# A change to a kernel

A Trainium2 kernel in raw Bass. Each change is traced through the code before it is run; then its result is given, and at the end why.

## The inputs

From the reference program:

~~~python
kernel_name = 'mk_hybrid_d2_jaxref_r8_a70ec0'
~~~

The reference program's inputs, by name, type and shape:

~~~text
L0_attn_a_hidden_states: float32 [8, 256, 256]
L0_attn_a_Wq: float32 [256, 256]
L0_attn_a_Wk: float32 [256, 256]
L0_attn_a_Wv: float32 [256, 256]
L0_attn_a_Wo: float32 [256, 256]
L0_attn_b_Wq: float32 [256, 256]
L0_attn_b_bq: float32 [256]
L0_attn_b_Wk: float32 [256, 256]
L0_attn_b_bk: float32 [256]
L0_attn_b_Wv: float32 [256, 256]
L0_attn_b_bv: float32 [256]
L0_attn_b_Wo: float32 [256, 256]
L0_attn_b_bo: float32 [256]
L0_ffn_weight: float32 [256, 256]
L0_ffn_scale_weight: float32 [256]
L0_ffn_bias: float32 [256]
L1_attn_a_qkv_w: float32 [768, 256]
L1_attn_a_qkv_norm_w: float32 [256]
L1_attn_a_proj_w: float32 [256, 256]
L1_attn_a_proj_norm_w: float32 [256]
L1_attn_a_norm_w: float32 [256]
L1_attn_a_s: float32 [16]
L1_attn_b_Wq: float32 [256, 256]
L1_attn_b_Wk: float32 [256, 256]
L1_attn_b_Wv: float32 [256, 256]
L1_attn_b_Wo: float32 [256, 256]
L1_attn_b_bo: float32 [256]
L1_attn_b_lq1: float32 [8]
L1_attn_b_lq2: float32 [8]
L1_attn_b_lk1: float32 [8]
L1_attn_b_lk2: float32 [8]
L1_ffn_W1: float32 [1024, 256]
L1_ffn_W2: float32 [256, 1024]
L1_ffn_W3: float32 [1024, 256]
~~~

## The kernel

This version passes the check below. Parts that the changes do not touch are left out, as marked.

~~~python
from contextlib import ExitStack
import concourse.bass as bass
from concourse import mybir
F32 = mybir.dt.float32
F32R = mybir.dt.float32r
ALU = mybir.AluOpType
ACT = mybir.ActivationFunctionType
AX = mybir.AxisListType
P = 128
B = 8
S = 256
C = 256
CT = C // P
TT = S // P
HID = 1024
HT = HID // P
# ... lines 17 to 23 left out
GROUP = 4
GROUPS = S // GROUP
BLOCKS = 8
# ... lines 27 to 33 left out
ROUNDS = 8
# ... lines 35 to 46 left out
def increments(st):
    n = dict(stats=TT, meanvar=TT, vareps=1, rstd=1, xn=TT, xT=1, xh=1, xl=1, y=1, xres=1)
    if st.name == "ret1":
        n.update(rstd_sq=1, ms2=1, ms2e=1, r2=1, rr=1, xh=CT)
    if st.name in ("ffn0", "attn_b0", "attn_b1"):
        n.update(xbias=1)
    if st.kind == "ffn1":
        n.update(y=0, up=HT // 2, silu=HT // 2, hid=HT // 2, hh=HT // 2, hl=HT // 2, down=HT // 2, xres=TT)
    if st.kind in ("narrow", "wide"):
        n.update(qp=1, kp=1, vp=1, qh=1, ql=1, kh=1, kl=1, vev=1)
        n.update(scoresT=st.n_exp, probs=st.n_exp, pv=st.n_exp, outT=st.n_out, out_tok=st.n_out,
                 normed=st.n_out, aT=1, ah=1, al=1)
# ... lines 59 to 61 left out
        n.update(qh=4, ql=4, kh=CT, kl=CT, pv=4)
    if st.kind == "narrow":
        n.update(pv=st.n_out, out_tok=TT, normed=TT, qstore=32, kstore=32, qload=32 * st.slots, kload=32 * st.slots,
                 qload2=32 * st.slots, kload2=32 * st.slots)
        if st.n_max:
            n.update(recip=TT, maxrows=32 * st.slots)
    if st.kind == "tokens":
        n.update(qp=1, kp=1, vp=1, qh=1, ql=1, kh=1, kl=1, vev=1, qstore=64, kstore=64, qload=16 * 3 * GROUP, kload=32)
        n.update(scores=TT, clamped=TT, smax=TT, less=TT, probs=TT, psum=TT, recip=TT, lamrec=TT, part=TT, dT=TT, dTe=1,
                 vstore=16, vload=16 * BLOCKS, pv=TT, outT=TT, ostore=16, oload=16 * GROUP, aT=1, ah=1, al=1,
                 clip=1, sq=1, ssq=1, ssqe=1, hpow=1, inrange=1, hr=1, hn=1)
    if st.name == "ret1":
        n.update(n1=1, n2=1, sq1=1, sq2=1, e1=1, e2=1, rn1=1, rn2=1)
        n.update(ah=CT)
    if st is STAGES[-1]:
        n.update(stored=16)
# ... lines 78 to 82 left out
        self.sem = {k: ctx.enter_context(nc.semaphore(f"s_{k}")) for k in names}
# ... lines 84 to 89 left out
def build(nc, T, out):
    ctx = ExitStack()
    with ctx:
        def sb(name, shape, dt=F32):
            return ctx.enter_context(nc.sbuf_tensor(name, shape, dt))
        def sem(name):
            return ctx.enter_context(nc.semaphore(name))
        sig = Signals(ctx, nc)
# ... lines 98 to 103 left out
        with nc.sbuf_tensor("below", [P, 1024], F32), nc.sbuf_tensor("w2_staged", [P, 2, HT, C], F32R) as w2_staged:
# ... lines 105 to 107 left out
        W = {}
# ... lines 109 to 112 left out
        with nc.sbuf_tensor("r1_K1", [P, ROUNDS, S], F32R) as r1_K1, nc.sbuf_tensor("r1_V1", [P, TT, 16, 32], F32) as r1_V1, \
                nc.sbuf_tensor("r1_pr2", [P, 1024], F32) as r1_pr2, nc.sbuf_tensor("r1_V2", [P, TT, 16, 32], F32) as r1_V2:
            pass
        with nc.sbuf_tensor("b1_Q", [P, HALVES * GROUP * GROUPS], F32R) as b1_Q:
# ... lines 117 to 124 left out
        with nc.sbuf_tensor("a0_Q2", [P, ROUNDS, S], F32R) as a0_Q2, nc.sbuf_tensor("a0_K1", [P, ROUNDS, S], F32R) as a0_K1, \
                nc.sbuf_tensor("a0_V1", [P, TT, 16, 32], F32) as a0_V1, nc.sbuf_tensor("a0_V2", [P, TT, 16, 32], F32) as a0_V2, \
                nc.sbuf_tensor("a0_pr2", [P, 1024], F32) as a0_pr2, nc.sbuf_tensor("a0_pr3", [P, 1024], F32) as a0_pr3:
            pass
        weights(w1=HID, w3=HID)
        with nc.sbuf_tensor("a0_K2", [P, ROUNDS, S], F32R) as a0_K2, nc.sbuf_tensor("a0_V3", [P, TT, 16, 32], F32) as a0_V3, \
                nc.sbuf_tensor("a0_OS", [P, 3, S], F32) as a0_OS:
            pass
        with nc.sbuf_tensor("mask", [P, 16, S], F32) as mask:
            pass
        w2_tile = sb("w2", [P, 2, HT, C], F32R)
# ... lines 136 to 139 left out
        bv, bo0, bo1, bf = sb("bv", [P, C]), sb("bo0", [P, C]), sb("bo1", [P, C]), sb("bf", [P, C])
        rowbias = {"ffn0": bf, "attn_b0": bo0, "attn_b1": bo1}
        qkvn, projn, nwb = sb("qkvn", [P, CT]), sb("projn", [P, CT]), sb("nwb", [P, C])
# ... lines 143 to 150 left out
        var_eps, rstd = sb("ve", [P, TT]), sb("rstd", [P, TT])
        ms2, ms2e, r2, rr = sb("ms2", [P, TT]), sb("ms2e", [P, TT]), sb("r2", [P, TT]), sb("rr", [P, TT])
        xn = sb("xn", [P, TT, C])
        xT = (sb("xT_h", [P, CT, S], F32R), sb("xT_l", [P, CT, S], F32R))
# ... lines 155 to 162 stand in the diff
        mx = sb("mx", [P, TT, 32])
        MT = (sb("MT_h", [P, S], F32R), sb("MT_l", [P, S], F32R))
        prob_bufs = [sb(f"pr{i}", [P, TT * 512]) for i in range(2)]
        OS = sb("OS", [P, S])
        b1_VB = scratch[:, 0:4096].rearrange("p (q e d) -> p q e d", e=BLOCKS, d=16)
        o_row = (0, 32, 64, 112)
        b1_P = V[:].rearrange("p a h d -> p (a h d)").rearrange("p (g b) -> p g b", g=GROUPS)
        tok_max, weight_sum = sb("m1", [P, HALVES]), sb("r1", [P, TT, HALVES])
        half_scale, half_sum = sb("half_scale", [P, 1]), sb("half_sum", [P, 64])
        rec = sb("rec", [P, TT, 8])
        silu_first = sb("silu_first", [P, 1])
        ON = sb("ON", [P, TT, C])
        ON2 = sb("ON2", [P, TT, C])
# ... lines 176 to 181 stand in the diff
        hid = [tuple(Qs[:, 512 * n:512 * n + 512].rearrange("p (a t) -> p a t", a=2) for n in (2 * k, 2 * k + 1))
               for k in range(2)]
        r2t, hr0 = sb("r2t", [P, TT]), sb("hr0", [P, 32])
        absw = tmpw.rearrange("p (j n) -> p j n", j=4)
        Q_rings = {"attn_a0": [Qs[:, n * 2048:(n + 1) * 2048].rearrange("p (g t) -> p g t", g=ROUNDS) for n in range(2)] + [a0_Q2[:]]}
        Q_rings["ret1"] = Q_rings["attn_a0"][0:2]
        K_rings = {"attn_a0": [Ks, a0_K1, a0_K2], "ret1": [Ks, r1_K1]}
# ... lines 189 to 195 left out
        q_groups = nc.dram_tensor("q_groups", [2, 2, GROUP, C, GROUPS], F32, kind="Internal").ap()
        o_groups = nc.dram_tensor("o_groups", [2, P, GROUPS * 16], F32, kind="Internal").ap()
        v_tokens = nc.dram_tensor("v_tokens", [2, S, C], F32, kind="Internal").ap()
        k_groups = nc.dram_tensor("k_groups", [2, 2, GROUP, C, GROUPS], F32, kind="Internal").ap()
        SC = [ctx.enter_context(nc.psum_tensor(f"SC{i}", [P, 1024], F32)) for i in range(2)]
        OT = [ctx.enter_context(nc.psum_tensor(f"OT{i}", [P, 512], F32)) for i in range(2)]
        pa = ctx.enter_context(nc.psum_tensor("pa", [P, 512], F32))
        pb = ctx.enter_context(nc.psum_tensor("pb", [P, 512], F32))
# ... lines 204 to 250 left out
            def wait(name, k, alone=apart):
                eng.wait_ge(sig.sem[name], i * per[name] + (base[name] + k))
                if alone:
                    eng.sem_inc(passed, 1)
# ... lines 255 to 275 left out
        def due(g, offset):
            b, r = divmod(g - offset, ROUNDS)
            return [b] if r == 0 and 0 <= b < B else []
# ... lines 279 to 284 left out
            def wait(name, b, k):
                if 0 <= b < B:
                    eng.wait_ge(sig.sem[name], b * per[name] + base[name] + k)
                    if apart:
                        eng.sem_inc(passed, 1)
            return wait
        def joined(q):
            return q.rearrange("p a n -> p (a n)")
# ... lines 293 to 295 left out
        def _(sp):
# ... lines 297 to 307 left out
            for dst, n in ((bq, "b0_bq"), (bk, "b0_bk"), (qkvn, "r1_qkvn"), (projn, "r1_projn")):
                sp.dma_start(dst[:], T[n]).then_inc(const_in, 16)
            for dst, n in ((bv[:], "b0_bv"), (bo0[:], "b0_bo"), (bo1[:], "b1_bo"), (bf[:], "f0_b"), (swb, "f0_s"), (nwb[:], "r1_nw")):
                sp.dma_start(dst, T[n].rearrange("(a n) -> a n", a=1).to_broadcast([P, C])).then_inc(const_in, 16)
            for j, n in enumerate(("lq1", "lk1", "lq2", "lk2")):
                sp.dma_start(lamv[:, j, :], T[n].rearrange("(a n) -> a n", a=1).to_broadcast([P, 8])).then_inc(const_in, 16)
            for n in ("f0", "b0_q", "w1"):
                load_raw(sp, n, raw_first)
            for j, n in enumerate(("r1_q", "r1_k", "r1_v", "r1_o")):
                sp.dma_start(absw[:, j, :].rearrange("p (t n) -> p t n", t=CT), T[n].rearrange("(t p) n -> p t n", p=P)).then_inc(abs_in, 16)
            sp.wait_ge(primed, 1)
            for s, st in enumerate(STAGES):
                if st.kind == "narrow":
                    stage_start(sp, s)
                    wait = waits_of(sp, s)
                    Qr, Kr = Q_rings[st.name], K_rings[st.name]
                    def store(b, low, stored, loaded, parts, dram):
                        wait(low, b, 1)
                        wait(loaded, b - 2, 64)
                        wait(loaded + "2", b - 2, 64)
                        for term in range(2):
                            sp.dma_start(dram[b % 2, :, term].rearrange("u p t -> p u t"), parts[term][:].bitcast(F32))\
                              .then_inc(sig.sem[stored], 16)
# ... lines 331 to 333 left out
                    def load_q(b, half):
                        wait("scoresT", b - len(Qr), 4 * half + 4)
                        wait("scores" if st.n_max else "scoresT", b - 1, 4 * half + 1)
                        wait("qstore", b, 32)
# ... lines 338 to 342 left out
                    def load_k(b, half):
                        if s == 0 and b == 0:
                            sp.wait_ge(k_ready, 2 * len(Kr))
                        wait("scoresT", b - len(Kr), 4 * half + 4)
                        wait("scores" if st.n_max else "scoresT", b - 1, 4 * half + 1)
                        wait("kstore", b, 32)
                        arrived = ("kload", "kload2")[half]
                        for u in range(st.slots):
                            r0 = st.rows * u
                            fetch(Kr, b, slice(r0, r0 + 16), half, k_dram[b % 2, u, 0].rearrange("(d j) n -> d j n", j=ROUNDS), arrived)
                            fetch(Kr, b, slice(r0 + 16, r0 + 48), half, k_dram[b % 2, u].rearrange("t (d j) n -> (t d) j n", j=ROUNDS), arrived)
# ... lines 354 to 360 left out
                    for g in BAND:
# ... lines 362 to 373 left out
                        else:
                            for b in due(g, -12):
                                store(b, "ql", "qstore", "qload", QT, q_dram)
                            for b in due(g, -10):
                                store(b, "kl", "kstore", "kload", KT, k_dram)
                            for half in range(2):
                                for b in due(g, 4 * half - 8):
                                    load_q(b, half)
                                for b in due(g, 4 * half - 7):
                                    load_k(b, half)
                if st.kind == "tokens":
                    stage_start(sp, s)
                    sp.wait_ge(stack_clear, 2)
                    wait = waits_of(sp, s)
                    def store(b, low, stored, loaded, n_loaded, parts, dram):
                        wait(low, b, 1)
                        wait(loaded, b - 2, n_loaded)
                        for term in range(2):
                            for c in range(CT):
                                sp.dma_start(dram[b % 2, term, :, c * P:(c + 1) * P].rearrange("i p g -> p i g"),
                                             parts[term][:, c, :].rearrange("p (i g) -> p i g", i=GROUP).bitcast(F32)).then_inc(sig.sem[stored], 16)
                    def load_q(b):
                        wait("scores", b - 1, TT)
# ... lines 397 to 410 stand in the diff
                        for e in range(BLOCKS):
                            sp.dma_start(b1_VB[16 * e:16 * e + 16, :, e, :],
                                         v_tokens[b % 2].rearrange("(q e) (b d) -> e b q d", e=BLOCKS, d=16)[e]).then_inc(sig.sem["vload"], 16)
                    def load_out(b):
                        wait("ostore", b, 16)
                        wait("hn", b - 1, 1)
                        for i in range(GROUP):
                            r = 64 * (i % 2)
                            sp.dma_start(ON[r:r + 64, i // 2, :].rearrange("g (a d) -> g a d", d=16),
                                         o_groups[b % 2, o_row[i]:o_row[i] + 16].rearrange("a (g d) -> g a d", d=16)).then_inc(sig.sem["oload"], 16)
# ... lines 421 to 435 stand in the diff
                        wait, prev = in_stage(sp, s, i)
                        wait("xres", sig.per[s]["xres"])
                        sp.dma_start(out[i].rearrange("(t p) c -> p t c", p=P), x[:, i, :].rearrange("p (t c) -> p t c", t=TT))\
                          .then_inc(sig.sem["stored"], 16)
                    sp.wait_ge(sig.sem["stored"], sig.total["stored"])
        @block.gpsimd
        def _(pool):
# ... lines 443 to 449 left out
            def prepare(names):
                for n in names:
# ... lines 452 to 458 left out
                    low = len(W[n]) > 1 and W[n][1]
# ... lines 460 to 469 left out
                    if n == "w2":
                        v = tmpw.rearrange("p (t n) -> p t n", t=HT)
                        h, low = w2_raw
# ... lines 473 to 514 left out
            for s, st in enumerate(STAGES):
                stage_start(pool, s)
                ret = st.name == "ret1"
                def rstd_of(b):
                    wait, prev = in_stage(pool, s, b)
                    wait("meanvar", TT)
                    pool.tensor_scalar(var_eps[:], mean_var[:, :, 1], LN_EPS, None, ALU.add).then_inc(sig.sem["vareps"], 1)
                    wait("vareps", 1)
                    pool.tensor_tensor(rstd[:], var_eps[:], half_pow[:, 0:TT], ALU.pow).then_inc(sig.sem["rstd"], 1)
                    if st.name == "ret1":
                        wait("ms2", 1)
                        pool.tensor_scalar(ms2e[:], ms2[:], F32_EPS, None, ALU.add).then_inc(sig.sem["ms2e"], 1)
                        wait("ms2e", 1)
                        pool.tensor_tensor(r2[:], ms2e[:], half_pow[:, 0:TT], ALU.pow).then_inc(sig.sem["r2"], 1)
                    if st.name in rowbias and st.kind != "tokens":
                        row_bias(b)
                def row_bias(b):
                        wait, prev = in_stage(pool, s, b)
                        wait("xn", TT)
                        xv = x[:, bass.ds(b, 1), :].rearrange("p a (t c) -> p (a t) c", t=TT)
                        bb = rowbias[st.name][:].rearrange("p (a c) -> p a c", a=1).to_broadcast([P, TT, C])
                        pool.tensor_tensor(xv, xv, bb, ALU.add).then_inc(sig.sem["xbias"], 1)
                def norm_scale(b, q, e, r, eps, at):
                    wait, prev = in_stage(pool, s, b)
                    wait(q, 1)
                    pool.tensor_scalar(ssqe[:, at:at + TT], ssq[:, at:at + TT], 1.0 / C, eps, ALU.mult, ALU.add).then_inc(sig.sem[e], 1)
# ... lines 541 to 545 left out
                def token_heads(b):
# ... lines 547 to 560 left out
                def clipped(b):
                    wait, prev = in_stage(pool, s, b)
                    wait("oload", 16 * GROUP)
                    prev("aT")
# ... lines 565 to 567 left out
                if st.kind == "narrow":
                    for g in BAND:
                        if ret:
# ... lines 571 to 574 left out
                            for b in due(g, -20):
                                rstd_of(b)
                        else:
                            for b in due(g, -22):
                                rstd_of(b)
                                if b in (1, 3):
                                    todo[b // 2]()
                    continue
# ... lines 583 to 595 stand in the diff
            wait("pv", o + 1)
            if o:
                wait("out_tok", o)
            else:
                prev("out_tok")
            act.activation(OS[0:65, :], OT[o % 2][0:65, 0:S], ACT.Copy).then_inc(sig.sem["outT"], 1)
        @block.scalar
        def _(act):
# ... lines 604 to 607 left out
            for n in A0:
                act.activation(W[n][0][:], a0_raw[n], ACT.Copy).then_inc(a0_high, 1)
# ... lines 610 to 612 left out
            def narrow(s, st):
# ... lines 614 to 617 left out
                def x_high(b):
                    wait("xT", b, 1)
                    wait("vp", b - 1, 1)
                    if ret:
                        for t in range(CT):
                            act.activation(xT[0][:, t, :], pa[:, t * S:(t + 1) * S], ACT.Copy, scale=qkvn[:, t:t + 1]).then_inc(sig.sem["xh"], 1)
                    else:
                        act.activation(joined(xT[0][:]), pa[:], ACT.Copy).then_inc(sig.sem["xh"], 1)
                def q_high(b):
                    wait("qp", b, 1)
                    wait("qstore", b - 1, 32)
                    act.activation(joined(QT[0][:]), pb[:], ACT.Copy, scale=a).then_inc(sig.sem["qh"], 1)
                def k_high(b):
                    wait("kp", b, 1)
                    wait("kstore", b - 1, 32)
                    act.activation(joined(KT[0][:]), pa[:], ACT.Copy, scale=a).then_inc(sig.sem["kh"], 1)
                def v_out(b):
                    if b == 0:
                        act.wait_ge(ones_done, 2 + len(V_rings["attn_a0"]) + (2 if ret else 0))
                    wait("vp", b, 1)
                    wait("pv", b - len(Vr), st.n_out)
                    act.activation(Vr[b % len(Vr)][:, :, :, 0:16], pb[:].rearrange("p (t h d) -> p t h d", t=TT, h=16), ACT.Copy, scale=a)\
                       .then_inc(sig.sem["vev"], 1)
                def max_high(b):
                    wait("maxT", b, 1)
                    wait("maxrows", b - 1, 64)
                    act.activation(MT[0][0:16, :], OT[1][0:16, 0:S], ACT.Copy, scale=-1.0).then_inc(sig.sem["maxh"], 1)
                def probs(b, r):
                    wait("scoresT", b, r + 1)
                    old = b * ROUNDS + r - len(pr)
                    wait("pv", old // ROUNDS, old % ROUNDS // 2 + 1)
                    act.activation(pr[(b * ROUNDS + r) % len(pr)][:], SC[1][:], ACT.Exp, scale=st.scale).then_inc(sig.sem["probs"], 1)
                def out_high(b, o):
# ... lines 651 to 654 left out
                    act.activation(OSr[n % len(OSr)], OT[0][:, 0:S], ACT.Copy).then_inc(sig.sem["outT"], 1)
                def a_high(b):
                    wait("aT", b, 1)
                    wait("y", b - 1, 1)
                    if ret:
                        for t in range(CT):
                            act.activation(aT[0][:, t, :], pb[:, t * S:(t + 1) * S], ACT.Copy, scale=projn[:, t:t + 1]).then_inc(sig.sem["ah"], 1)
                    else:
                        act.activation(joined(aT[0][:]), pb[:], ACT.Copy).then_inc(sig.sem["ah"], 1)
                def squares(b, src, at, done):
                    for t in range(TT):
                        ins = act.activation(sq[:, t, :], src[:, t, :], ACT.Square, accum_out=ssq[:, at + t:at + t + 1])
                    ins.then_inc(sig.sem[done], 1)
                for g in BAND:
# ... lines 669 to 693 left out
                    else:
                        for b in due(g, 8):
                            max_high(b)
                        for b, r in running(g, 12):
                            probs(b, r)
# ... lines 699 to 703 left out
                        for b in due(g, -8):
                            v_out(b)
# ... lines 706 to 711 left out
            def tokens(s, st):
                wait = waits_of(act, s)
                def high(b, out, ps, made, free, n_free, done):
                    wait(made, b, 1)
                    wait(free, b - 1, n_free)
# ... lines 717 to 724 stand in the diff
                def turned(b):
                    wait("dT", b, TT)
                    wait("pv", b - 1, TT)
                    act.activation(b1_DT[:].rearrange("p n a -> p (n a)"), OT[0][:], ACT.Copy).then_inc(sig.sem["dTe"], 1)
                def heads_out(b, h):
                    wait("pv", b, h + 1)
                    wait("ostore", b - 1, 16)
                    act.activation(b1_O[:, 512 * h:512 * h + 512], OT[h][:], ACT.Copy).then_inc(sig.sem["outT"], 1)
                def load_q(b):
                    wait("scores", b - 1, TT)
# ... lines 735 to 741 stand in the diff
                def squares(b):
                    wait("clip", b, 1)
# ... lines 744 to 750 stand in the diff
                       .then_inc(sig.sem["kload"], 16)
                def store_out(b):
                    wait("outT", b, TT)
# ... lines 754 to 783 stand in the diff
                    act.wait_ge(dve_setup, 2)
                    act.activation(lamp[:, :, 2:3], lamp[:, :, 0:1], ACT.Exp).then_inc(act_setup, 1)
                if st.kind == "ffn1" and s == 5:
                    for t in range(0, HT, 2):
                        act.wait_ge(had_ps, t // 2 + 1)
                        act.activation(W["w2"][0][:, t:t + 2, :].rearrange("p a n -> p (a n)"), OT[t // 2 % 2][:], ACT.Copy)\
# ... lines 790 to 804 left out
                def x_high(b):
                    wait, prev = in_stage(act, s, b)
                    wait("xT", 1)
                    prev({"ffn0": "y", "ffn1": "up"}.get(st.kind, "vp"))
                    act.activation(joined(xT[0][:]), fp[0], ACT.Copy).then_inc(sig.sem["xh"], 1)
# ... lines 810 to 825 left out
                def back(i, ahead):
# ... lines 827 to 831 left out
                    if st.kind == "ffn1":
                        for r in range(HT // 2):
# ... lines 834 to 846 left out
                            act.activation(hid[r % 2][0][:].rearrange("p a n -> p (a n)"), hidden_f[:], ACT.Copy).then_inc(sig.sem["hh"], 1)
                    if st.kind == "wide":
                        wait("maxT", 1)
                        prev("scoresT")
                        act.activation(MT[0][0:4, :], pa[0:4, 0:S], ACT.Copy, scale=-1.0).then_inc(sig.sem["maxh"], 1)
                        for r in range(st.n_exp):
# ... lines 853 to 857 left out
                            act.activation(prob_bufs[r % 2][:], SC[r % 2][:], ACT.Exp, scale=st.scale).then_inc(sig.sem["probs"], 1)
# ... lines 859 to 863 left out
                        wait("aT", 1)
                        prev("y")
                        act.activation(joined(aT[0][:]), pa[:], ACT.Copy).then_inc(sig.sem["ah"], 1)
                sequences(act, [x_high, qk_high], back)
        @block.vector
        def _(dve):
# ... lines 870 to 878 left out
            def narrow(s, st):
# ... lines 880 to 918 left out
                        ins.then_inc(sig.sem["xl"], 1)
                    else:
                        dve.tensor_tensor(joined(xT[1][:]), pa[:], joined(xT[0][:]).bitcast(F32), ALU.subtract).then_inc(sig.sem["xl"], 1)
                def low(b, parts, ps, high, done):
                    wait(high, b, 1)
                    dve.scalar_tensor_tensor(out=joined(parts[1][:]), in0=ps[:], scalar=a, in1=joined(parts[0][:]).bitcast(F32),
                                             op0=ALU.mult, op1=ALU.subtract).then_inc(sig.sem[done], 1)
# ... lines 926 to 944 left out
                    dve.tensor_tensor(to[:, :, 1, P:S], of[:, :, 1, P:S], heads[:, :, 0:P], ALU.mult).then_inc(sig.sem["probs"], 1)
                def heads_out(b, half):
# ... lines 947 to 975 left out
                        ins.then_inc(sig.sem["al"], 1)
                    else:
                        dve.tensor_tensor(joined(aT[1][:]), pb[:], joined(aT[0][:]).bitcast(F32), ALU.subtract).then_inc(sig.sem["al"], 1)
# ... lines 979 to 1034 left out
            def tokens(s, st):
                wait = waits_of(dve, s)
                dve.wait_ge(dve_setup, 7)
                def stats(b):
                    for t in range(TT):
                        dve.bn_stats(bn_parts[:, t, :], x[:, b, t * C:(t + 1) * C]).then_inc(sig.sem["stats"], 1)
# ... lines 1041 to 1043 left out
                def normalise(b):
                    wait("rstd", b, 1)
                    wait("xT", b - 1, 1)
# ... lines 1047 to 1049 left out
                def low(b, out, ps, high, done):
                    wait(high, b, 1)
                    dve.tensor_tensor(joined(out[1][:]), ps[:], joined(out[0][:]).bitcast(F32), ALU.subtract).then_inc(sig.sem[done], 1)
# ... lines 1053 to 1056 left out
                def less_maximum(b, h):
                    wait("scores", b, h + 1)
# ... lines 1059 to 1064 left out
                def weights_of(b, h):
                    wait("probs", b, h + 1)
# ... lines 1067 to 1078 left out
                def square_sums(b):
                    wait("sq", b, 1)
                    dve.tensor_reduce(ssq[:], sq[:].rearrange("p t (h d) -> p (t h) d", d=16), AX.X, ALU.add).then_inc(sig.sem["ssq"], 1)
                def residual(b):
                    wait("y", b, 1)
# ... lines 1084 to 1109 stand in the diff
                ret = st.name == "ret1"
                if s == 1:
                    dve.wait_ge(const_in, n_const)
                    dve.tensor_copy(had[:], had_raw[:]).then_inc(had_done, 1)
                    dve.tensor_copy(sel[:].rearrange("a b c -> a (b c)"), sel_raw).then_inc(had_done, 1)
# ... lines 1115 to 1132 left out
                    dve.tensor_reduce(qscale[:, 0:1], pb[:, 0:3], AX.X, ALU.add).then_inc(abs_sum, 1)
                    dve.tensor_copy(qscale[:, 1:2], pb[:, 3:4]).then_inc(abs_sum, 1)
                    dve.wait_ge(abs_sum, 2)
                    dve.tensor_scalar(qscale[:, 0:1], qscale[:, 0:1], 1.0 / (3 * C * C), 1e-5, ALU.mult, ALU.max).then_inc(abs_sum, 1)
                    dve.tensor_scalar(qscale[:, 1:2], qscale[:, 1:2], 1.0 / (C * C), 1e-5, ALU.mult, ALU.max).then_inc(abs_sum, 1)
# ... lines 1138 to 1156 left out
                def stats(b):
                    wait, prev = in_stage(dve, s, b)
                    for t in range(TT):
                        dve.bn_stats(bn_parts[:, t, :], x[:, bass.ds(b, 1), t * C:(t + 1) * C]).then_inc(sig.sem["stats"], 1)
# ... lines 1161 to 1170 left out
                def x_low(b):
                    wait, prev = in_stage(dve, s, b)
                    wait("xh", 1)
                    dve.tensor_tensor(joined(xT[1][:]), fp[0], joined(xT[0][:]).bitcast(F32), ALU.subtract).then_inc(sig.sem["xl"], 1)
                def qk_low(b):
                    wait, prev = in_stage(dve, s, b)
                    wait("qh", 4)
                    for n in range(4):
                        t, r0 = n // 2, 64 * (n % 2)
                        dve.scalar_tensor_tensor(out=QM[1][r0:r0 + 64, n, :], in0=fp[1][r0:r0 + 64, t * S:(t + 1) * S],
                                                 scalar=bq[r0:r0 + 64, t:t + 1], in1=QM[0][r0:r0 + 64, n, :].bitcast(F32),
                                                 op0=ALU.add, op1=ALU.subtract).then_inc(sig.sem["ql"], 1)
                    wait("kh", CT)
                    for t in range(CT):
                        dve.scalar_tensor_tensor(out=KT[1][:, t, :], in0=fp[2][:, t * S:(t + 1) * S], scalar=bk[:, t:t + 1],
                                                 in1=KT[0][:, t, :].bitcast(F32), op0=ALU.add, op1=ALU.subtract).then_inc(sig.sem["kl"], 1)
                def v_wide(b):
                    wait, prev = in_stage(dve, s, b)
                    wait("vp", 1)
# ... lines 1190 to 1193 left out
                    ins.then_inc(sig.sem["vev"], 1)
# ... lines 1195 to 1205 left out
                def heads_out(wait, prev, o):
                    wait("out_tok", o + 1)
                    ps = (pb, pa)[o % 2]
                    if o == 0:
                        prev("aT")
                    else:
                        wait("normed", o)
                    pv_ = ps[:, 0:TT * 65].rearrange("p (t c) -> p t c", t=TT)
                    dve.reciprocal(rec[:, :, 0:1], pv_[:, :, 64:65]).then_inc(sig.sem["recip"], 1)
                    wait("recip", o + 1)
                    for t in range(TT):
                        ins = dve.tensor_scalar(ON[:, t, 64 * o:64 * o + 64], pv_[:, t, 0:64], rec[:, t, 0:1], None, ALU.mult)
                    ins.then_inc(sig.sem["normed"], 1)
# ... lines 1219 to 1254 left out
                        dve.tensor_tensor(joined(aT[1][:]), pa[:], joined(aT[0][:]).bitcast(F32), ALU.subtract).then_inc(sig.sem["al"], 1)
# ... lines 1256 to 1275 left out
        def _(pe):
            def narrow(s, st, turn, channels_out, tokens_out, w):
# ... lines 1278 to 1281 left out
                def x_turned(b):
                    wait("xn", b, TT)
                    wait("kl", b - 1, 1)
                    if not ret:
                        wait("xres", b - 6, 1)
                    turn(xn, pa, "xT")
                def q_out(b):
                    wait("xl", b, 1)
                    wait("vev", b - 1, 1)
                    wait("al", b - 5, 1)
                    channels_out(pb, wq, "qp")
                def k_out(b):
                    wait("xl", b, 1)
                    if ret:
                        wait("normed", b - 3, TT)
                    channels_out(pa, wk, "kp")
                def v_out(b):
                    wait("ql", b, 1)
                    tokens_out(pb, xT, wv, "vp")
# ... lines 1301 to 1304 left out
                def scores(b, r):
                    loaded(b, r)
                    if r == 0:
                        wait("rowmax", b - 1, ROUNDS)
                    else:
                        wait("rowmax", b, r)
                    k, t = divmod(r, 2)
                    for g in (2 * k, 2 * k + 1):
                        for u in range(2):
                            rows = slice(64 * u, 64 * u + TERMS)
                            ins = pe.matmul(SC[0][:, 512 * u + S * (g % 2):512 * u + S * (g % 2) + S], Qr[b % len(Qr)][rows, g, t * P:(t + 1) * P],
                                            Kr[b % len(Kr)][rows, g, :], start=True, stop=True)
                    ins.then_inc(sig.sem["scores"], 1)
# ... lines 1318 to 1342 left out
                def attend(b, o):
# ... lines 1344 to 1357 left out
                def to_tokens(b, half):
# ... lines 1359 to 1362 left out
                    elif half:
                        wait("xl", b + 3, 1)
                        wait("kl", b + 2, 1)
# ... lines 1366 to 1377 left out
                def a_turned(b):
                    wait("n2" if ret else "normed", b, 1 if ret else TT)
                    wait("vev", b + 4, 1)
                    wait("al", b - 1, 1)
                    turn(ONr[b % len(ONr)], pb, "aT")
                def y_out(b):
                    wait("al", b, 1)
# ... lines 1385 to 1388 left out
                    else:
                        wait("kl", b + 5, 1)
                    tokens_out(OT[1] if ret else pa, aT, wo, "y")
                for g in BAND:
# ... lines 1393 to 1414 left out
                    else:
# ... lines 1416 to 1421 left out
                        for o in range(st.n_out):
                            for b in due(g, 14 + 2 * o):
                                attend(b, o)
# ... lines 1425 to 1430 left out
                        for b in due(g, -18):
                            x_turned(b)
                        for b in due(g, -15):
                            k_out(b)
                        for b in due(g, -13):
                            q_out(b)
                        for b in due(g, -9):
                            v_out(b)
                        for b in due(g, 29):
                            y_out(b)
            def tokens(s, st, turn, channels_out, tokens_out, w):
# ... lines 1442 to 1448 stand in the diff
                    wait("kl", b - 1, 1)
                    turn(xn, pa, "xT")
                def q_out(b):
                    wait("xl", b, 1)
                    wait("vev", b - 1, 1)
                    wait("xres", b - 5, 1)
                    channels_out(pb, wq, "qp")
                def k_out(b):
                    wait("xl", b, 1)
                    channels_out(pa, wk, "kp")
                def v_out(b):
                    wait("ql", b, 1)
                    tokens_out(pb, xT, wv, "vp")
                def scores(b, h):
                    if h == 0:
# ... lines 1464 to 1469 stand in the diff
                    ins.then_inc(sig.sem["scores"], 1)
                def b1_rows(q, g):
                    return q[0:96, :, g]
                def turned(b, h):
                    wait("part", b, h + 1)
                    if h == 0:
                        wait("outT", b - 1, 1)
                    for n in range(4 * h, 4 * h + 4):
                        ins = pe.matmul(OT[0][:, 64 * n:64 * n + 64], b1_P[:, 8 * n:8 * n + 8, :].rearrange("p g b -> p (g b)"), half_sum[:],
                                        start=True, stop=True)
                    ins.then_inc(sig.sem["dT"], 1)
                def attend(b, h):
                    if h == 0:
                        wait("vload", b, 16 * BLOCKS)
                    else:
                        wait("al", b - 2, 1)
                    wait("outT", b - 1, h + 1)
                    wait("dTe", b, 1)
                    for n in range(4):
                        for i in range(GROUP):
                            a0 = 16 * min(i, 2)
                            ins = pe.matmul(OT[h][32 * i:32 * i + 32, P * n:P * n + P], b1_DT[:, 4 * h + n, a0:a0 + 32],
# ... lines 1492 to 1494 left out
                def a_turned(b):
                    wait("hn", b, 1)
                    wait("outT", b + 1, TT)
                    wait("al", b - 1, 1)
                    turn(ON2, OT[1], "aT")
                def y_out(b):
                    wait("al", b, 1)
# ... lines 1502 to 1531 stand in the diff
            for s, st in enumerate(STAGES):
                stage_start(pe, s)
                split_done(pe, st.name)
                if s == 1:
                    pe.wait_ge(abs_rows, 4)
                    pe.matmul(pb[:, 0:4], ones[:], absum[:], start=True, stop=True).then_inc(abs_ps, 1)
# ... lines 1538 to 1540 left out
                if st.name == "ffn1" and s == 5:
                    for t in range(0, HT, 2):
                        if t >= 4:
                            pe.wait_ge(w2_l_done, t // 2 - 1)
                        for u in range(2):
                            for n, q in enumerate(w2_raw):
                                ins = pe.matmul(OT[t // 2 % 2][:, u * C:(u + 1) * C], had[:], q[:, t + u, :], start=n == 0, stop=n == 1)
# ... lines 1548 to 1573 left out
                def x_turned(b):
                    wait, prev = in_stage(pe, s, b)
                    wait("xn", TT)
                    if st.kind in ("ffn0", "ffn1"):
                        prev("xl")
                    turn(xn, fp[0], "xT")
                def qk(b):
                    wait, prev = in_stage(pe, s, b)
                    if pre:
                        wait("xl", 1)
# ... lines 1584 to 1589 left out
                def scores(b, r):
                    wait, prev = in_stage(pe, s, b)
                    if r >= 2:
                        wait("rowmax", r - 1)
                    for n in range(4):
                        dst, t = SC[r % 2][:, n * S:(n + 1) * S], r
                        ins = three(pe, dst, [q[:, n, t * P:(t + 1) * P] for q in QM], [q[:, n // 2, :] for q in KT], True, True)
                    ins.then_inc(sig.sem["scores"], 1)
                def scores_t(b, r):
                    wait, prev = in_stage(pe, s, b)
                    if r >= 2:
                        wait("probs", r - 1)
# ... lines 1602 to 1609 left out
                def early(b):
                    wait, prev = in_stage(pe, s, b)
                    wait("kl", CT)
                    wait("vev", 1)
                    for r in range(EARLY):
                        scores(b, r)
                def back(i, ahead):
                    wait, prev = in_stage(pe, s, i)
                    if st.kind == "ffn0":
                        wait("xl", 1)
# ... lines 1620 to 1649 left out
                    if st.kind == "wide":
# ... lines 1651 to 1656 left out
                        def attend(r):
                            wait("probs", r + 1)
                            p = prob_bufs[r % 2][:].rearrange("p (k h t) -> p k h t", k=TT, h=2)
                            for u in range(2):
                                o = 2 * r + u
                                if o >= 2:
                                    wait("outT", o - 1)
                                for kt in range(TT):
                                    ins = pe.matmul(OT[o % 2][0:65, 0:S], Vw[:, kt, o, :], p[:, kt, u, :], start=kt == 0, stop=kt == 1)
                                ins.then_inc(sig.sem["pv"], 1)
# ... lines 1667 to 1750 left out
~~~

## The check

Each version is built for the chip and then run in the instruction-level simulator with its race detector on. The run must end, and the outputs must be finite and agree with the reference within bounds. A version can fail by a data race, a semaphore race, a deadlock, NaN or inf, wrong values, a read of memory that it has not written, or a refusal by the build. The simulator fills memory that was never written with NaN and refuses most reads of bytes that still belong to an earlier tile.

## Change 1, to the kernel above

~~~diff
--- before.py
+++ after.py
@@ -155,8 +155,8 @@
         QT = (sb("QT_h", [P, CT, S], F32R), sb("QT_l", [P, CT, S], F32R))
         KT = (sb("KT_h", [P, CT, S], F32R), sb("KT_l", [P, CT, S], F32R))
         V = sb("V", [P, TT, 16, 32])
-        with nc.sbuf_tensor("b1_O", [P, GROUPS * 16], F32) as b1_O, nc.sbuf_tensor("b1_V", [P, 2, TT, C], F32) as b1_V, \
-                nc.sbuf_tensor("b1_DT", [P, BLOCKS, 64], F32) as b1_DT:
+        with nc.sbuf_tensor("b1_O", [P, GROUPS * 16], F32) as b1_O, nc.sbuf_tensor("b1_V", [P, TT, C], F32) as b1_V, \
+                nc.sbuf_tensor("b1_DT", [P, BLOCKS, 64], F32) as b1_DT, nc.sbuf_tensor("b1_K2", [P, 2048], F32R) as b1_K2:
             pass
         Qs = sb("Qs", [P, 8 * 2 * S], F32R)
         Ks = sb("Ks", [P, 8, S], F32R)
@@ -176,6 +176,7 @@
         sq = sb("sq", [P, TT, C])
         sel_raw = sq[:].rearrange("p t c -> p (t c)")
         swb = ON2[:, 0, :]
+        b1_K = [Ks[:].rearrange("p g t -> p (g t)"), b1_K2[:]]
         ssq, ssqe, hr = sb("ssq", [P, 32]), sb("ssqe", [P, 32]), sb("hr", [P, 32])
         aT = (sb("aT_h", [P, CT, S], F32R), sb("aT_l", [P, CT, S], F32R))
         silu_gate, hidden_f = (q[:].rearrange("p t c -> p (t c)") for q in (ON, ON2))
@@ -397,14 +398,14 @@
                         wait("qstore", b, 64)
                         blocks = b1_Q[:].rearrange("p (h i n) -> p h i n", h=2, i=GROUP)
                         for t3, term in enumerate((0, 1, 0)):
-                            for i in (0, 1):
+                            for i in (0, 1, 2) if t3 < 2 else (0, 1):
                                 r = 32 * t3 + DEPTH1 * i
                                 sp.dma_start(blocks[r:r + DEPTH1, :, i, :].bitcast(F32),
                                              q_groups[b % 2, term, i].rearrange("(d h a) g -> d h (a g)", d=DEPTH1, h=2)).then_inc(sig.sem["qload"], 16)
                     def store_v(b):
                         wait("vev", b, 1)
                         wait("vload", b - 2, 16 * BLOCKS)
-                        sp.dma_start(v_tokens[b % 2].rearrange("(t p) c -> p t c", p=P), b1_V[:, b % 2]).then_inc(sig.sem["vstore"], 16)
+                        sp.dma_start(v_tokens[b % 2].rearrange("(t p) c -> p t c", p=P), b1_V[:]).then_inc(sig.sem["vstore"], 16)
                     def load_v(b):
                         wait("vstore", b, 16)
                         wait("pv", b - 1, TT)
@@ -421,15 +422,15 @@
                     for g in BAND:
                         for b in due(g, -7):
                             load_q(b)
-                        for b in due(g, 1):
+                        for b in due(g, 2):
                             load_v(b)
-                        for b in due(g, 14):
+                        for b in due(g, -13):
+                            store(b, "ql", "qstore", "qload", 16 * 3 * GROUP, QT, q_groups)
+                        for b in due(g, -12):
+                            store(b, "kl", "kstore", "kload", 32, KT, k_groups)
+                        for b in due(g, 13):
                             load_out(b)
                         for b in due(g, -11):
-                            store(b, "ql", "qstore", "qload", 16 * 3 * GROUP, QT, q_groups)
-                        for b in due(g, -10):
-                            store(b, "kl", "kstore", "kload", 32, KT, k_groups)
-                        for b in due(g, -9):
                             store_v(b)
                 if s == len(STAGES) - 1:
                     for i in range(B):
@@ -583,13 +584,13 @@
                 if st.kind == "tokens":
                     for g in BAND:
                         for b in due(g, 16):
+                            token_heads(b)
+                        for b in due(g, -13):
+                            row_bias(b)
+                        for b in due(g, -19):
+                            rstd_of(b)
+                        for b in due(g, 15):
                             clipped(b)
-                        for b in due(g, 17):
-                            token_heads(b)
-                        for b in due(g, -12):
-                            row_bias(b)
-                        for b in due(g, -17):
-                            rstd_of(b)
                     continue
                 sequences(pool, [rstd_of], back, range(1, len(todo) + 1), lambda n: todo[n]())
         def evac_out(act, st, wait, prev, o):
@@ -717,8 +718,8 @@
                     act.activation(joined(out[0][:]), ps[:], ACT.Copy).then_inc(sig.sem[done], 1)
                 def v_out(b):
                     wait("vp", b, 1)
-                    wait("vstore", b - 2, 16)
-                    act.activation(joined(b1_V[:, b % 2]), pb[:], ACT.Copy).then_inc(sig.sem["vev"], 1)
+                    wait("vstore", b - 1, 16)
+                    act.activation(joined(b1_V[:]), pb[:], ACT.Copy).then_inc(sig.sem["vev"], 1)
                 def probs(b, h):
                     wait("less", b, h + 1)
                     act.activation(prob_bufs[h][:], prob_bufs[h][:], ACT.Exp, scale=st.scale).then_inc(sig.sem["probs"], 1)
@@ -735,7 +736,7 @@
                     wait("qstore", b, 64)
                     blocks = b1_Q[:].rearrange("p (h i n) -> p h i n", h=2, i=GROUP)
                     for t3, term in enumerate((0, 1, 0)):
-                        for i in (2, 3):
+                        for i in (3,) if t3 < 2 else (2, 3):
                             r = 32 * t3 + DEPTH1 * i
                             act.dma_start(blocks[r:r + DEPTH1, :, i, :].bitcast(F32),
                                           q_groups[b % 2, term, i].rearrange("(d h a) g -> d h (a g)", d=DEPTH1, h=2)).then_inc(sig.sem["qload"], 16)
@@ -744,7 +745,8 @@
                     act.activation(joined(sq[:]), joined(ON2[:]), ACT.Square, scale=1.0 / 4).then_inc(sig.sem["sq"], 1)
                 def load_k(b):
                     wait("kstore", b, 64)
-                    Kg = Ks[:].rearrange("p g t -> p (g t)")
+                    wait("scores", b - 2, TT)
+                    Kg = b1_K[b % 2]
                     act.dma_start(Kg[0:32].bitcast(F32), k_groups[b % 2, 0].rearrange("i (d k) g -> (i d) (k g)", d=DEPTH1))\
                        .then_inc(sig.sem["kload"], 16)
                     act.dma_start(Kg[32:96].bitcast(F32), k_groups[b % 2].rearrange("t i (d k) g -> (t i d) (k g)", d=DEPTH1))\
@@ -754,30 +756,33 @@
                     wait("oload", b - 2, 16 * GROUP)
                     act.dma_start(o_groups[b % 2], b1_O[:]).then_inc(sig.sem["ostore"], 16)
                 for g in BAND:
+                    for b in due(g, 8):
+                        turned(b)
+                    for h in range(TT):
+                        for b in due(g, 9):
+                            heads_out(b, h)
+                    for b in due(g, 9):
+                        store_out(b)
+                    for b in due(g, 1):
+                        probs(b, 0)
                     for b in due(g, -7):
                         load_q(b)
-                        load_k(b)
-                    for h in range(TT):
-                        for b in due(g, 7 + h):
-                            heads_out(b, h)
-                        for b in due(g, 1 + h):
-                            probs(b, h)
-                    for b in due(g, 6):
-                        turned(b)
-                    for b in due(g, 8):
-                        store_out(b)
-                    for b in due(g, 16):
-                        squares(b)
-                    for b in due(g, 20):
+                    for b in due(g, -16):
+                        high(b, xT, pa, "xT", "vp", 1, "xh")
+                    for b in due(g, -14):
+                        high(b, QT, pb, "qp", "qstore", 64, "qh")
+                    for b in due(g, 18):
                         high(b, aT, OT[1], "aT", "y", 1, "ah")
                     for b in due(g, -13):
-                        high(b, xT, pa, "xT", "vp", 1, "xh")
+                        high(b, KT, pa, "kp", "kstore", 64, "kh")
+                    for b in due(g, 3):
+                        probs(b, 1)
                     for b in due(g, -12):
-                        high(b, QT, pb, "qp", "qstore", 64, "qh")
-                    for b in due(g, -11):
-                        high(b, KT, pa, "kp", "kstore", 64, "kh")
+                        v_out(b)
+                    for b in due(g, 15):
+                        squares(b)
                     for b in due(g, -10):
-                        v_out(b)
+                        load_k(b)
             for s, st in enumerate(STAGES):
                 stage_start(act, s)
                 if s == 1:
@@ -1084,26 +1089,27 @@
                     wait("xbias", b, 1)
                     dve.tensor_tensor(x[:, b, :], x[:, b, :], pb[:], ALU.add).then_inc(sig.sem["xres"], 1)
                 for g in BAND:
+                    for b in due(g, 16):
+                        square_sums(b)
+                    for b in due(g, -16):
+                        low(b, xT, pa, "xh", "xl")
                     for h in range(TT):
                         for b in due(g, 1 + h):
                             less_maximum(b, h)
+                    for b in due(g, -14):
+                        low(b, QT, pb, "qh", "ql")
+                    for b in due(g, 18):
+                        low(b, aT, OT[1], "ah", "al")
+                    for b in due(g, -13):
+                        low(b, KT, pa, "kh", "kl")
+                    for h in range(TT):
                         for b in due(g, 3 + h):
                             weights_of(b, h)
-                    for b in due(g, 17):
-                        square_sums(b)
-                    for b in due(g, 20):
-                        low(b, aT, OT[1], "ah", "al")
-                    for b in due(g, -13):
-                        low(b, xT, pa, "xh", "xl")
-                    for b in due(g, -12):
-                        low(b, QT, pb, "qh", "ql")
-                    for b in due(g, -11):
-                        low(b, KT, pa, "kh", "kl")
-                    for b in due(g, 23):
+                    for b in due(g, 22):
                         residual(b)
-                    for b in due(g, -18):
+                    for b in due(g, -20):
                         stats(b)
-                    for b in due(g, -14):
+                    for b in due(g, -17):
                         normalise(b)
             for s, st in enumerate(STAGES):
                 stage_start(dve, s)
@@ -1442,7 +1448,6 @@
                 wait = waits_of(pe, s)
                 wq, wk, wv, wo = w
                 Qg = b1_Q[:].rearrange("p (n g) -> p n g", g=GROUPS)
-                Kg = Ks[:].rearrange("p a t -> p (a t)").rearrange("p (k g) -> p k g", g=GROUPS)
                 pe.wait_ge(dve_setup, 7)
                 def x_turned(b):
                     wait("xn", b, TT)
@@ -1464,6 +1469,7 @@
                         wait("qload", b, 16 * 3 * GROUP)
                         wait("kload", b, 32)
                     wait("clamped", b - 1, h + 1)
+                    Kg = b1_K[b % 2].rearrange("p (k g) -> p k g", g=GROUPS)
                     for n in range(HALVES):
                         g = HALVES * h + n
                         ins = pe.matmul(SC[h][:, 32 * n:32 * n + 32], b1_rows(Qg, g), b1_rows(Kg, g), start=True, stop=True)
@@ -1502,30 +1508,27 @@
                     wait("vev", b + 4, 1)
                     tokens_out(pb, aT, wo, "y")
                 for g in BAND:
-                    for b in due(g, 8):
-                        attend(b, 1)
-                    for b in due(g, 0):
-                        scores(b, 0)
-                    for b in due(g, 1):
-                        scores(b, 1)
-                    for b in due(g, 20):
+                    for h in range(TT):
+                        for b in due(g, 8):
+                            turned(b, h)
+                    for b in due(g, -16):
+                        x_turned(b)
+                    for h in range(TT):
+                        for b in due(g, 9):
+                            attend(b, h)
+                    for h in range(TT):
+                        for b in due(g, h):
+                            scores(b, h)
+                    for b in due(g, -14):
+                        q_out(b)
+                    for b in due(g, 18):
                         a_turned(b)
                     for b in due(g, -13):
-                        x_turned(b)
+                        k_out(b)
                     for b in due(g, -12):
-                        q_out(b)
-                    for b in due(g, 5):
-                        turned(b, 0)
-                    for b in due(g, -11):
-                        k_out(b)
-                    for b in due(g, 6):
-                        turned(b, 1)
-                    for b in due(g, -10):
                         v_out(b)
-                    for b in due(g, 22):
+                    for b in due(g, 21):
                         y_out(b)
-                    for b in due(g, 7):
-                        attend(b, 0)
             pe.wait_ge(primed, 1)
             pe.wait_ge(first_in, 48)
             pe.wait_ge(ones_done, 2 + len(V_rings["attn_a0"]))
~~~

### Trace

1. The diff in order.
 - Allocation: `b1_V` loses its two-slot dimension, and `b1_K2` [P, 2048] F32R is new in the same `with`.
 - `b1_K` pairs `Ks` with `b1_K2`.
 - The SP/ACT `load_q` split becomes (0,1,2)/(3,) for t3 < 2 and (0,1)/(2,3) for t3 = 2.
 - `store_v` and ACT `v_out` use the single `b1_V`, and the wait becomes `vstore` b-1.
 - SP and Pool offsets and order change.
 - ACT `load_k` gains `wait("scores", b - 2, TT)`, writes `b1_K[b % 2]`, and moves from -7 to -10, apart from `load_q`.
 - ACT and DVE offsets are reordered.
 - PE `scores` reads `b1_K[b % 2]`, and the PE offsets are reordered.

2. Space. The `with` block is followed by `pass`, so its tensors are overlaid by later ones, the first being `Qs`. `b1_O` is 64·16·4 = 4096 B, `b1_V` 2·256·4 = 2048, `b1_DT` 8·64·4 = 2048, `b1_K2` 8192. The sum is 16384 B. `Qs` is 8·2·256·4 = 16384 B. The overlay ends exactly where `Qs` ends, so `b1_K2` does not reach `Ks`. `Qs` serves `hid` and the attn_a0/ret1 rings, which belong to other stages. `stage_start`, whose body is left out, guards the border between stages.

3. Does every `b1_K2` byte that is read get written? `b1_rows` reads rows 0:96. `load_k` writes rows 0:32 and 32:96, each row 32·64 = 2048 elements. Batch 1 fills it completely before use, if the load is awaited correctly. Operand type F32R equals that of `Ks`, so the matmul pair is unchanged.

4. Count of `qload`. SP issues 3+3+2 = 8 and ACT 1+1+2 = 4, together 12 = 3·GROUP, matching `qload=16 * 3 * GROUP`. Each (t3, i) pair appears once. Both issuers wait for `scores` b-1, TT, so batch b-1's increments were consumed first.

5. Single `b1_V`. `v_out(b)` on ACT waits `vstore` (b-1, 16), and `store_v(b)` waits `vev` b. Slots: `v_out` -12, `store_v` -11, and `store_v(b-1)` at -19 relative to b. `b1_V` is not overwritten before its DMA has landed, and only one vstore is in flight.

6. PSUM `pb` and `pa`. `q_out(b)` at -14 waits `vev` b-1 and `xres` b-5. `residual(b-5)` sits at 22-40 = -18, earlier. `y_out(b)` at 21 waits `vev` b+4, which is at 32-12 = 20. The ring turns: v_out(b+4) 20, y_out(b) 21, residual(b) 22, q_out(b+5) 26. On `pa`, `x_turned(b)` at -16 waits `kl` b-1 at -21, and `k_out` waits `xl`.

7. OT banks. `turned(b, 0)` at 8 waits `outT` b-1, 1. ACT `turned` copies at 8 after `dT` TT, and `attend` at 9 waits `dTe` b. `a_turned(b)` at 18 waits `outT` b+1, TT, made at 17. `attend(b+2, 1)` at 25 waits `al` b, made at 18. No circular demand appears: both halves of `turned` precede `attend` on PE, and ACT's `turned` precedes `heads_out`.

8. Other possible cycles. SP `load_q(b)` at -7 waits `scores(b-1, 1)`, also at -7, which PE reaches after `attend(b-2)`. The latter needs `vload` b-2, issued by SP at -14. `load_out` 13 needs `ostore` from ACT at 9 and `hn` b-1 at 8. `clipped` 15, `squares` 15, `square_sums` 16, `token_heads` 16 and `a_turned` 18 stand in dependency order. `stats` -20, `rstd_of` -19, `normalise` -17, `x_turned` -16 likewise. `load_k(b)` -10 needs the K store at -12 and scores b-2 at -15. No hang is found in the printed waits.

9. Is `b1_K` protected against overwriting? `load_k(2)` writes `Ks` after `scores` (0, TT), and `load_k(3)` writes `b1_K2` after `scores` (1, TT). That write-after-read case is sound.

10. Is `kload` still counted safely? The semaphore gets two DMAs of 16 per batch, and PE waits `wait("kload", b, 32)` before `scores(b, 0)`. By hand: ACT issues `load_k(0)` at g = -10 and `load_k(1)` at g = -2; PE waits for base+32 at g = 0. `load_k(1)` waits `kstore` (1, 64) and `scores` b-2 = -1, which does not exist. So batch 1's loads can be issued before anyone has waited for batch 0's.

11. Can another chain force batch 0's loads to land? `kstore` (1) comes from SP `store(1, ...)`, which waits `kl` 1 and `kload` of batch -1, a no-op. `kl` 1 follows `kh` 1, which waits `kstore` 0, meaning stores rather than loads. `load_q(1)` would wait `scores` 0, but it is at g = 1, after `load_k(1)`. The chain is absent.

12. A middle trip: `load_k(4)` waits `kstore` 4 and `scores` (2, TT). The first implies, through `store(4)`, only `kload` 2. Batch 3's 32 increments may still be outstanding, while PE's wait for batch 3 is 4·32 above base. Batch 4 can add to that same value. Last trip: `load_k(7)` against batch 6 is the same.

13. Does the hardware's order save it? The Trainium skill's DMA page, on why a DMA increments by 16, says two DMAs in flight sharing a semaphore let the later one's early engine increments fill the earlier one's count. It also says the same queue does not order completion. Both DMAs being on ACT is therefore no protection. The old ACT order put `load_k(b)` behind `load_q(b)`'s `wait("scores", b - 1, TT)`, which retired `kload` b-1 first. The printed narrow `load_k` waits `scores`/`scoresT` b-1 for `4 * half + 1`, a wait that orders its arrivals so. The new tokens path has only b-2.

14. Remaining semaphores. `ostore` is serialised by `heads_out` waiting `ostore` b-1. `oload` is serialised by `hn` b-1, `vload` by `pv` b-1, and `kstore`/`qstore` by `high` waiting b-1. Only `kload` lost its serialisation.

15. Weighing. The forecast is a semaphore race on `kload`: PE's wait for batch b can be met by increments of batch b+1's loads. It exists on every batch pair, beginning with 0 and 1. A data race on `b1_K[0]` would be its consequence and ranks second. Space, PSUM rotation and deadlock give no earlier failure.

Verdict before the run: it fails with a semaphore race (chance of passing: 6 in 100).

### Result

The version failed with a semaphore race.

~~~text
SemaphoreRace: Activation (I-3851) increments semaphore 136:s_kload from 1057 to 1073 and is not ordered after PE (I-12990)'s wait for it >= 1057, which can be met by Activation (I-3831) (incremented it to 1041), Activation (I-3832) (incremented it to 1057) and also by Activation (I-3832) (incremented it to 1057) and this update: on hardware the wait may pass after either.
~~~

## Trying a fix

Steps 10 and 14 found it: PE (I-12990) waits for `s_kload` >= 1057, Activation (I-3831) and (I-3832) supply 1041 and 1057, and the next batch's `load_k` raises it to 1073. `wait("scores", b - 2, TT)` orders neither that wait nor those increments before it.

~~~diff
--- before.py
+++ after.py
@@ -746,5 +746,5 @@
                 def load_k(b):
                     wait("kstore", b, 64)
-                    wait("scores", b - 2, TT)
+                    wait("scores", b - 1, 1)
                     Kg = b1_K[b % 2]
                     act.dma_start(Kg[0:32].bitcast(F32), k_groups[b % 2, 0].rearrange("i (d k) g -> (i d) (k g)", d=DEPTH1))\
@@ -782,5 +782,5 @@
                     for b in due(g, 15):
                         squares(b)
-                    for b in due(g, -10):
+                    for b in due(g, -8):
                         load_k(b)
             for s, st in enumerate(STAGES):
~~~

`scores(b - 1, 0)` follows PE's `kload` wait for batch b-1, so `load_k(b)` now follows it too. The larger `scores` count also covers the buffer last read by batch b-2. The new risk is deadlock: PE makes that count at offset -8, from loads issued at -16 and -15, so `load_k` moves to -8, last in ACT's step. Both K buffers stay in use. A different fault hidden by the first remains the main doubt. Chance of passing: 83 in 100.

The patched version passed the check.

The run confirms that the two edits together clear the race and build no deadlock in the simulator; the patched version was not run on a chip. It cures the fault with a real order. It gives up the issue slot -10: a K load can no longer start before `scores(b - 1, 0)`, though it may still overlap `scores(b - 1, 1)`. Neither the wait nor the move to -8 was tested alone.

## Why change 1 failed

For a wait for at least a count, a further increment is safe when it is ordered after the wait or after the increments that the wait counted. The message shows that neither held. The Trainium skill's DMA page gives the reason: up to 16 engines post their increments separately, so a later DMA can fill an earlier one's count. Before the change, ACT's `load_q(b)` waited for all scores of b-1 ahead of `load_k(b)`. A chip would be harmed too: PE could read K rows that have not landed.

The trace in hindsight. Steps 10 to 13 decided it, and they hold. Step 2 left the stage border to `stage_start`, whose body is left out. Step 15's possible data race on `b1_K[0]` was never reported by itself; the patched version orders the reads behind loads that have fully landed. The patched version keeps the single `b1_V`, the new `qload` split, the overlay and the offsets outside `load_k`, so its pass settles the doubts of steps 2 and 4 to 8 for the simulator.

To carry over. When a DMA load gains a second buffer but keeps one completion semaphore, check that each issue is still ordered after the consumer's wait on the previous load, or after the increments which that wait counted; a wait that only frees the ring slot, two batches back, does neither. One semaphore per buffer would also keep the next load's increments out of that count.
